# A change to a kernel

A Trainium2 kernel in raw Bass. Each change is traced through the code before it is run; then its result is given, and at the end why.

## The inputs

From the reference program:

~~~python
kernel_name = 'mk_flamingo_gated_d1_seqx_r8_2be15c'
~~~

The reference program's inputs, by name, type and shape:

~~~text
x: float32 [8, 128, 128]
ctx_1024: float32 [8, 128, 128]
g_xattn: float32 [1]
g_ffn: float32 [1]
L0_xattn_Wq: float32 [128, 128]
L0_xattn_bq: float32 [128]
L0_xattn_Wkv: float32 [128, 256]
L0_xattn_bkv: float32 [256]
L0_xattn_Wout: float32 [128, 128]
L0_xattn_bout: float32 [128]
L0_ffn_Wg: float32 [8, 128]
L0_ffn_W1: float32 [8, 512, 128]
L0_ffn_b1: float32 [8, 512]
L0_ffn_Wo: float32 [128, 256]
L0_ffn_bo: float32 [128]
~~~

## The kernel

This version passes the check below. Parts that the changes do not touch are left out, as marked.

~~~python
import concourse.bass as bass
from concourse import mybir
from contextlib import ExitStack
def flamingo_gated_block(nc, x, cT, pack1, wqkv, pack2, w1t, w1s, out):
    fp32, fp32r, u32 = mybir.dt.float32, mybir.dt.float32r, mybir.dt.uint32
    ALU, ACT, AX = mybir.AluOpType, mybir.ActivationFunctionType, mybir.AxisListType
    P, T, D = x.shape
    NH = 16
    HD = D // NH
    HG = 4
    GP = P // HG
    SCALE = float(HD) ** -0.5
    _, NE, H2 = w1t.shape
    HH = H2 // 2
    LN_EPS, TOP_EPS = 1e-5, 1e-9
    PAIRS = NE // 2
    VB = 265
    es = ExitStack()
    with es:
        def sb(name, shape, dt=fp32):
            return es.enter_context(nc.sbuf_tensor(name, shape, dt))
        def sem(name):
            return es.enter_context(nc.semaphore(name))
# ... lines 24 to 29 left out
        w1l = sb("w1l", [D, NE, H2])
        ident = pk1[:, 0:128]
        bqc, bkc, bvc = pk1[:, 129:130], pk1[:, 130:131], pk1[:, 131:132]
        gates = pk1[:, 132:134]
# ... lines 34 to 69 left out
        o_sb = sb("o_sb", [P, 2, 2 * P])
        rden = sb("rden", [P, NH])
        att = sb("att", [P, 2, D])
        attT = sb("attT", [D, 2, P])
        x1 = xs
        stats2 = sb("stats2", [P, T, 6])
        mv2 = sb("mv2", [P, T, 2])
        var2 = sb("var2", [P, T])
        rstd2 = sb("rstd2", [P, T])
        xn2 = sb("xn2", [P, 2, D])
        x_hi, x_lo = q_hi, q_lo
        RB = 4
        lg = sb("lg", [P, T, NE])
        top8 = sb("top8", [P, RB, 8])
        idx8 = sb("idx8", [P, RB, 8], u32)
        idxf = sb("idxf", [P, RB, 2])
        dif8 = sb("dif8", [P, RB, 8])
        exp8 = sb("exp8", [P, RB, 8])
        neg8 = sb("neg8", [P, RB, 8])
        sum8 = sb("sum8", [P, RB])
        s2 = sb("s2", [P, RB])
        den2 = sb("den2", [P, RB])
        r2 = sb("r2", [P, RB])
        w2 = sb("w2", [P, RB, 2])
        eq8 = sb("eq8", [P, 2, RB, NE])
        comb = sb("comb", [P, T, NE])
        scomb = sb("scomb", [P, T])
        table = sb("table", [P, 1])
        w_hi = sb("w_hi", [D, NE, H2], fp32r)
        w_lo = sb("w_lo", [D, NE, H2], fp32r)
        sig = sb("sig", [P, 3, 2, HH])
        gl = sb("gl", [P, NE - 1, HH])
        gacc = sb("gacc", [P, 2, HH])
        gsum = sb("gsum", [P, 2, HH])
        gb = sb("gb", [P, HH])
        bo_share = sb("bo_share", [P, RB, D])
        gT = sb("gT", [P, 2, 2, P])
        y = sb("y", [P, 2, D])
        ps = es.enter_context(nc.psum_tensor("ps", [P, 8, 512], fp32))
        MXB, SCB, PVB, ATB, TMB = 0, 2, 4, 5, 6
        values_at, norm_at, logits_at = ps[:, PVB, 0:2 * P], ps[:, PVB, 0:P], ps[:, PVB, 0:NE]
        turned_at, down_at = ps[:, PVB, 0:2 * P], ps[:, ATB, 0:D]
        x_loaded = [sem(f"x_loaded{n}") for n in range(3)]
        ctx_loaded = [sem(f"ctx_loaded{n}") for n in range(2)]
        w1_loaded = [sem(f"w1_loaded{n}") for n in range(4)]
        out_stored = [sem(f"out_stored{n}") for n in range(2)]
        row_loaded = [sem(f"row_loaded{n}") for n in range(2)]
        q_stacked = [sem(f"q_stacked{n}") for n in range(3)]
        k_stacked = [sem(f"k_stacked{n}") for n in range(3)]
        pack1_loaded = sem("pack1_loaded")
        pack2_loaded = sem("pack2_loaded")
        wqkv_loaded = sem("wqkv_loaded")
        pe_xn_turned = sem("pe_xn_turned")
        pe_q_projected = sem("pe_q_projected")
        pe_k_projected = sem("pe_k_projected")
        pe_v_projected = sem("pe_v_projected")
        pe_max_scores = sem("pe_max_scores")
        pe_maxima_turned = sem("pe_maxima_turned")
        pe_scores = sem("pe_scores")
        pe_values = sem("pe_values")
        pe_values_turned = sem("pe_values_turned")
        pe_attended_turned = sem("pe_attended_turned")
        pe_attention_out = sem("pe_attention_out")
        pe_value_bias = sem("pe_value_bias")
        pe_xn2_turned = sem("pe_xn2_turned")
        pe_logits = sem("pe_logits")
        pe_hidden = sem("pe_hidden")
        pe_gated_turned = sem("pe_gated_turned")
        pe_ffn_out = sem("pe_ffn_out")
        act_tanh = sem("act_tanh")
# ... lines 140 to 173 left out
        dve_routed = sem("dve_routed")
        dve_gated = sem("dve_gated")
        dve_part_sums = sem("dve_part_sums")
        dve_gated_sums = sem("dve_gated_sums")
        dve_result = sem("dve_result")
        pool_constants = sem("pool_constants")
# ... lines 180 to 187 left out
        pool_w1_low = sem("pool_w1_low")
        pool_experts_added = sem("pool_experts_added")
        pool_bias_residual = sem("pool_bias_residual")
        pool_residual = sem("pool_residual")
        block = es.enter_context(nc.Block())
        def bc(ap, n):
            return ap.unsqueeze(2).to_broadcast([ap.shape[0], ap.shape[1], n])
        def rep(ap, n):
            return ap.unsqueeze(1).to_broadcast([ap.shape[0], n, ap.shape[1]])
        def on(t):
            return 0 <= t < T
        def flat(ap):
            return ap.rearrange("d t p -> d (t p)")
        def v_heads(b, n):
            return v_pad[:, b:b + n, 0:256].rearrange("p b (k c) -> p b k c", c=GP)
        def v_slot(t, half, k):
            cells = v_pad[:, :, :].rearrange("p b c -> p (b c)")
            at = t * 2 * VB + 256 * half + GP * k
            return cells[:, at:at + GP]
        BATCH = ((0, 2), (2, 4), (4, 8))
        KB, VPB, QB, XB = (7, 6, 7), (2, 3, 7), 4, 5
        FILL = {"start": 16, "stacking": 6, "front": 2, "lead": 2, 0: (1, 3), 1: (1, 2), 2: (1, 2), 3: (1, 2), 4: (2, 2)}
        LAST = T * PAIRS - 1
        LAST_ADDED = 3
        FIRST_PAIR_SLOT = 5
        LATE = 2 * (T - FIRST_PAIR_SLOT)
        HALF_FORM = LATE
        TURN = {LATE + 6: 0, LATE + 7: 1, **{PAIRS * (t + 1) + 2: t for t in range(2, T - 1)}}
        DOWN = {LATE + 7: 0, LATE + 8: 1, **{PAIRS * (t + 1) + 3: t for t in range(2, T - 1)}}
        ROUTED = ((0, 2), (2, 4), (4, 8))
        ROUTE_STAGES = 8
        ROUTE_LAST = {LATE + 6: (0, 1), LATE + 8: (2, 3), LATE + 9: (4, 5, 6, 7)}
        def route_of(t):
            return [b for b, (t0, t1) in enumerate(ROUTED) if t0 <= t < t1][0]
        def pairs_of(i):
            first = 2 * (i - FIRST_PAIR_SLOT)
            return (first, first + 1) if FIRST_PAIR_SLOT <= i < T else ()
        def pair_bank(n):
            return (0, 6)[n % 2] if n < LATE else (2, 0, 6)[(n - LATE) % 3]
        def pair_before(n):
            return n - 2 if n < LATE else {LATE: -1, LATE + 1: LATE - 2, LATE + 2: LATE - 1}.get(n, n - 3)
        def max_bank(t, half):
            return SCB if t < 2 and half == 1 else MXB
        @block.sync
        def _(sp):
# ... lines 233 to 238 left out
            def w1_in(c):
                e = slice(2 * c, 2 * c + 2)
                sp.dma_start(w1[:, e, :], w1t[:, e, :]).then_inc(w1_loaded[c], 16)
                sp.dma_start(w1l[:, e, :], w1s[:, e, :]).then_inc(w1_loaded[c], 16)
            def stack_piece(stack, piece, part, n, signal):
                t0, t1 = BATCH[n]
                sp.dma_start(stack[piece:128:4, :, t0:t1, :].rearrange("p g t c -> p g (t c)").bitcast(fp32),
                             flat(part[:, t0:t1, :]).bitcast(fp32)).then_inc(signal[n], 16)
            def keys_stacked(n):
                sp.wait_ge(act_k_ones, n + 1)
                sp.wait_ge(act_k_high, n + 1)
                stack_piece(k_stack, 0, k_hi, n, k_stacked)
                stack_piece(k_stack, 2, k_hi, n, k_stacked)
                sp.wait_ge(dve_k_low, n + 1)
                stack_piece(k_stack, 1, k_lo, n, k_stacked)
            def queries_stacked(n):
                sp.wait_ge(pool_q_zeroed, n + 1)
                sp.wait_ge(act_q_high, n + 1)
                stack_piece(q_stack, 0, q_hi, n, q_stacked)
                stack_piece(q_stack, 1, q_hi, n, q_stacked)
                sp.wait_ge(dve_q_low, n + 1)
                stack_piece(q_stack, 2, q_lo, n, q_stacked)
            def maxima_stacked(t):
                sp.wait_ge(act_max_row, t + 1)
                sp.dma_start(q_stack[3:128:32, :, t, :].bitcast(fp32),
                             max_row[:, t % 2, :].bitcast(fp32)).then_inc(row_loaded[t % 2], 16)
# ... lines 265 to 281 left out
            for n in range(2):
                sp.wait_ge(out_stored[n], 16 * (T // 2))
        @block.gpsimd
        def _(pool):
            def queries_zeroed(n):
                t0, t1 = BATCH[n]
                nc.gpsimd.memset(q_stack[:, :, t0:t1, :].bitcast(fp32), 0.0).then_inc(pool_q_zeroed, 1)
            nc.gpsimd.memset(half_pow[:, :], -0.5).then_inc(pool_constants, 1)
            queries_zeroed(0)
            queries_zeroed(1)
            nc.gpsimd.memset(neg_max[:, :, :], 0.0).then_inc(pool_constants, 1)
            nc.gpsimd.memset(xn2[:, :, D - 1:D], 1.0).then_inc(pool_constants, 1)
            nc.gpsimd.memset(v_pad[:, T:2 * T, :], 0.0).then_inc(pool_v_zeroed, 1)
            pool.wait_ge(pool_constants, 1)
            def inverse_deviation(n):
                t0, t1 = BATCH[n]
                pool.wait_ge(dve_variances, n + 1)
                nc.gpsimd.tensor_tensor(rstd[:, t0:t1], var_eps[:, t0:t1], half_pow[:, t0:t1],
                                        ALU.pow).then_inc(pool_rstd, 1)
            def normalized(t):
                nc.gpsimd.tensor_scalar(xn[:, t, :], xs[:, t, :], mv[:, t, 0:1], rstd[:, t:t + 1], ALU.subtract,
                                        ALU.mult).then_inc(pool_xn, 1)
            def w1_centred(e):
                pool.wait_ge(w1_loaded[e // 2], 32)
                nc.gpsimd.tensor_tensor(w1[:, e, :], w1[:, e, :], w1l[:, e, :],
                                        ALU.subtract).then_inc(pool_w1_centred, 1)
            def w1_low(e):
                pool.wait_ge(act_w1_high, e + 1)
                nc.gpsimd.tensor_tensor(w_lo[:, e, :], w1[:, e, :], w_hi[:, e, :].bitcast(fp32),
                                        ALU.subtract).then_inc(pool_w1_low, 1)
            inverse_deviation(0)
            inverse_deviation(1)
            pool.wait_ge(pool_rstd, 2)
            normalized(2)
            normalized(3)
            queries_zeroed(2)
            inverse_deviation(2)
            pool.wait_ge(pool_rstd, 3)
            for t in range(4, T):
                normalized(t)
            w1_centred(0)
            w1_centred(1)
            pool.wait_ge(dve_v_zeroed, 1)
            pool.wait_ge(pool_v_zeroed, 1)
            nc.gpsimd.memset(v_heads(0, 2 * T)[:, :, :, HD:HD + 1], 1.0).then_inc(pool_v_ones, 1)
            def second_norm(t):
                pool.wait_ge(dve_variance2, t + 1)
                nc.gpsimd.tensor_tensor(rstd2[:, t:t + 1], var2[:, t:t + 1], half_pow[:, 0:1],
                                        ALU.pow).then_inc(pool_rstd2, 1)
                pool.wait_ge(pool_rstd2, t + 1)
                if t == 0:
                    pool.wait_ge(pool_constants, 3)
                if t >= 2:
                    pool.wait_ge(pe_xn2_turned, t - 1)
                nc.gpsimd.tensor_scalar(xn2[:, t % 2, 0:D - 1], x1[:, t, 0:D - 1], mv2[:, t, 0:1], rstd2[:, t:t + 1],
                                        ALU.subtract, ALU.mult).then_inc(pool_xn2, 1)
            def expert_added(t, e):
                pool.wait_ge(dve_gated, NE * t + e + 1)
                if e > 1:
                    pool.wait_ge(pool_experts_added, (NE - 3) * t + e - 1)
                nc.gpsimd.tensor_tensor(gacc[:, t % 2, :], gacc[:, t % 2, :], gl[:, e - 1, :],
                                        ALU.add).then_inc(pool_experts_added, 1)
            def pair_added(n):
                t, j = n // PAIRS, n % PAIRS
                for e in (2 * j, 2 * j + 1):
                    if 1 <= e < (NE - 2 if t < T - 1 else LAST_ADDED + 1):
                        expert_added(t, e)
            def bias_residual(b):
                t0, t1 = ROUTED[b]
                pool.wait_ge(dve_routed, ROUTE_STAGES * (b + 1))
                if b == 0:
                    pool.wait_ge(act_ffn_weights, 2)
                else:
                    pool.wait_ge(pool_bias_residual, 2 * b)
                nc.gpsimd.tensor_tensor(bo_share[:, 0:t1 - t0, :], rep(bob_t[:, :], t1 - t0),
                                        bc(scomb[:, t0:t1], D), ALU.mult).then_inc(pool_bias_residual, 1)
                pool.wait_ge(pool_bias_residual, 2 * b + 1)
                nc.gpsimd.tensor_tensor(x1[:, t0:t1, :], x1[:, t0:t1, :], bo_share[:, 0:t1 - t0, :],
                                        ALU.add).then_inc(pool_bias_residual, 1)
            for i in range(T + 1):
                if i == 1:
                    pool.wait_ge(dve_bout_scaled, 1)
                    nc.gpsimd.tensor_tensor(x1[:, :, :], xs[:, :, :], rep(bout_t[:, :], T),
                                            ALU.add).then_inc(pool_residual, 1)
                if on(i - 2):
                    second_norm(i - 2)
                if 0 <= i < NE - 2:
                    w1_centred(i + 2)
                for e in {0: (0,), 1: (1,), 2: (2,), 3: (3, 4), 4: (5,), 5: (6,), 6: (7,)}.get(i, ()):
                    w1_low(e)
                for n in pairs_of(i):
                    pair_added(n)
                if i == T - 1:
                    bias_residual(0)
            for n in range(LATE, T * PAIRS):
                if n == LATE + 2:
                    second_norm(T - 1)
                pair_added(n)
# ... lines 380 to 384 left out
        def _(act):
            act.dma_start(cts[:, 0:4], cT[:, 0:4]).then_inc(ctx_loaded[0], 16)
            act.dma_start(cts[:, 4:T], cT[:, 4:T]).then_inc(ctx_loaded[1], 16)
            def keys_high(n):
                t0, t1 = BATCH[n]
                act.wait_ge(pe_k_projected, n + 1)
                nc.scalar.activation(flat(k_hi[:, t0:t1, :]), ps[:, KB[n], 0:(t1 - t0) * P], ACT.Identity,
                                     bias=bkc).then_inc(act_k_high, 1)
            def inputs_turned(n):
                t0, t1 = BATCH[n]
                act.wait_ge(pe_xn_turned, n + 1)
                nc.scalar.copy(flat(xT[:, t0:t1, :]), ps[:, XB, 0:(t1 - t0) * P]).then_inc(act_xT, 1)
            def queries_high(n):
                t0, t1 = BATCH[n]
                act.wait_ge(pe_q_projected, n + 1)
                nc.scalar.activation(flat(q_hi[:, t0:t1, :]), ps[:, QB, 0:(t1 - t0) * P], ACT.Identity,
                                     bias=bqs[:, :]).then_inc(act_q_high, 1)
            def values_in(n):
                t0, t1 = BATCH[n]
                act.wait_ge(pe_v_projected, n + 1)
                nb = 2 * (t1 - t0)
                nc.scalar.copy(v_heads(2 * t0, nb)[:, :, :, 0:HD],
                               ps[:, VPB[n], 0:(t1 - t0) * P].rearrange("p (b k c) -> p b k c", b=nb,
                                                                       c=HD)).then_inc(act_v, 1)
            def exp(t, half):
                act.wait_ge(pe_scores, 2 * t + half + 1)
                if t >= 2:
                    act.wait_ge(pe_values, 2 * (t - 2) + half + 1)
                nc.scalar.activation(probs[:, t % 2, half, :, :], ps[:, SCB:SCB + 2, :], ACT.Exp).then_inc(act_probs, 1)
            def values_out(t):
                act.wait_ge(pe_values, 2 * (t + 1))
                if t >= 2:
                    act.wait_ge(pe_values_turned, t - 1)
                nc.scalar.copy(o_sb[:, t % 2, :], values_at).then_inc(act_values, 1)
            def x_high(t):
                if t == 0:
                    for n in range(3):
                        act.wait_ge(q_stacked[n], 48)
                act.wait_ge(pe_xn2_turned, t + 1)
                nc.scalar.copy(x_hi[:, t, :], norm_at).then_inc(act_x_high, 1)
            def maxima_row(t):
                act.wait_ge(pe_maxima_turned, t + 1)
                if t >= 2:
                    act.wait_ge(row_loaded[t % 2], 16 * (t // 2))
                nc.scalar.copy(max_row[:, t % 2, :], ps[0:NH, TMB, 0:P]).then_inc(act_max_row, 1)
            def attended_out(t):
                act.wait_ge(pe_attended_turned, t + 1)
                if t >= 2:
                    act.wait_ge(pe_attention_out, t - 1)
                nc.scalar.copy(attT[:, t % 2, :], ps[:, ATB, 0:P]).then_inc(act_attended, 1)
            def logits_out(t):
                act.wait_ge(pe_logits, t + 1)
                nc.scalar.copy(lg[:, t, :], logits_at).then_inc(act_logits, 1)
            def router_exp(b):
                act.wait_ge(dve_routed, ROUTE_STAGES * b + 2)
                n = ROUTED[b][1] - ROUTED[b][0]
                if b < 2:
                    nc.scalar.activation(exp8[:, 0:n, :], dif8[:, 0:n, :], ACT.Exp).then_inc(act_router_exp, 1)
                else:
                    nc.scalar.activation(exp8[:, 0:n, :], dif8[:, 0:n, :], ACT.Sigmoid)
                    nc.scalar.activation(neg8[:, 0:n, :], dif8[:, 0:n, :], ACT.Sigmoid,
                                         scale=-1.0).then_inc(act_router_exp, 1)
            def w1_high(e):
                act.wait_ge(pool_w1_centred, e + 1)
                nc.scalar.copy(w_hi[:, e, :], w1[:, e, :]).then_inc(act_w1_high, 1)
            def sigmoid(n):
                if n >= 3:
                    act.wait_ge(dve_gated, 2 * (n - 2))
                b = pair_bank(n)
                if n < HALF_FORM:
                    act.wait_ge(pe_hidden, n + 1)
                    nc.scalar.activation(sig[:, n % 3, :, :], ps[:, b:b + 2, HH:H2], ACT.Tanh,
                                         scale=0.5).then_inc(act_half_sigmoids, 1)
                    act.wait_ge(act_half_sigmoids, n + 1)
                    nc.scalar.activation(sig[:, n % 3, :, :], sig[:, n % 3, :, :], ACT.Copy, bias=0.5,
                                         scale=0.5).then_inc(act_sigmoids, 1)
                    return
                for k, e in enumerate(((0, 2),) if n < LAST else ((0, 1), (1, 2))):
                    act.wait_ge(pe_hidden, n + 1 + k)
                    nc.scalar.activation(sig[:, n % 3, e[0]:e[1], :], ps[:, b + e[0]:b + e[1], HH:H2],
                                         ACT.Sigmoid).then_inc(act_sigmoids, 1)
            def hidden_out(t):
                act.wait_ge(pe_gated_turned, t + 1)
                if t >= 2:
                    act.wait_ge(pe_ffn_out, t - 1)
                nc.scalar.copy(gT[:, t % 2, :, :], turned_at).then_inc(act_gated, 1)
            def keys_ones(n):
                t0, t1 = BATCH[n]
                for g in range(HG):
                    last = nc.scalar.activation(flat(k_stack[:, g, t0:t1, :]), idle[:, 0:(t1 - t0) * P], ACT.Copy,
                                                bias=1.0)
                last.then_inc(act_k_ones, 1)
# ... lines 477 to 498 left out
            nc.scalar.activation(wout_t[:, :], wout, ACT.Copy, scale=tanh_g[:, 0:1]).then_inc(act_out_weights, 1)
            nc.scalar.activation(bvl[:, :], ident, ACT.Identity, bias=bvc, scale=0.0).then_inc(act_out_weights, 1)
            maxima_row(1)
            for i in range(T):
# ... lines 503 to 510 left out
                if i == T - 1:
                    router_exp(1)
                if pairs_of(i):
                    sigmoid(pairs_of(i)[0])
                exp(i, 1)
                if on(i - 3):
# ... lines 517 to 519 left out
                if i > FIRST_PAIR_SLOT:
                    sigmoid(pairs_of(i)[1])
                if on(i - 1):
                    attended_out(i - 1)
                if on(i - 3):
                    logits_out(i - 3)
                if i == FIRST_PAIR_SLOT:
                    sigmoid(pairs_of(i)[1])
                if i == 0:
                    nc.scalar.activation(woT[:, :, :].rearrange("p k d -> p (k d)"), wo_in, ACT.Copy,
# ... lines 530 to 534 left out
            values_out(T - 1)
            for n in range(LATE, T * PAIRS):
                sigmoid(n)
                if n == LATE:
# ... lines 539 to 556 left out
        def _(dve):
            chain = [0]
            def link(ins):
                chain[0] += 1
                ins.then_inc(dve_chain, 1)
                dve.wait_ge(dve_chain, chain[0])
            def statistics(n):
                tiles = range(*BATCH[n])
                dve.wait_ge(x_loaded[n], 16)
                for t in tiles:
                    last = nc.vector.bn_stats(stats[:, t, :], xs[:, t, :])
                link(last)
                for t in tiles:
                    last = nc.vector.bn_aggr(mv[:, t, :], stats[:, t, :])
                link(last)
                nc.vector.tensor_scalar(var_eps[:, tiles[0]:tiles[-1] + 1], mv[:, tiles[0]:tiles[-1] + 1, 1],
                                        LN_EPS, None, ALU.add).then_inc(dve_variances, 1)
            def normalized(t):
                nc.vector.tensor_scalar(xn[:, t, :], xs[:, t, :], mv[:, t, 0:1], rstd[:, t:t + 1],
                                        ALU.subtract, ALU.mult).then_inc(dve_xn, 1)
            def keys_low(n):
                t0, t1 = BATCH[n]
                dve.wait_ge(act_k_high, n + 1)
                nc.vector.scalar_tensor_tensor(flat(k_lo[:, t0:t1, :]), ps[:, KB[n], 0:(t1 - t0) * P], bkc,
                                               flat(k_hi[:, t0:t1, :]).bitcast(fp32), ALU.add,
                                               ALU.subtract).then_inc(dve_k_low, 1)
            def queries_low(n):
                t0, t1 = BATCH[n]
                dve.wait_ge(act_q_high, n + 1)
                nc.vector.scalar_tensor_tensor(flat(q_lo[:, t0:t1, :]), ps[:, QB, 0:(t1 - t0) * P], bqs[:, :],
                                               flat(q_hi[:, t0:t1, :]).bitcast(fp32), ALU.add,
                                               ALU.subtract).then_inc(dve_q_low, 1)
            def maxima(t, half):
                dve.wait_ge(pe_max_scores, 2 * t + half + 1)
                b = max_bank(t, half)
                if half == 0 and t >= 2:
                    dve.wait_ge(pe_maxima_turned, t - 1)
                if half == 0 and t == 0:
                    dve.wait_ge(pool_constants, 3)
                nc.vector.tensor_reduce(neg_max[:, t % 2, 8 * half:8 * half + 8].rearrange("p (b g) -> p b g", b=2),
                                        ps[:, b:b + 2, :].rearrange("p b (g j) -> p b g j", g=HG),
                                        AX.X, ALU.max, negate=True).then_inc(dve_maxima, 1)
            def attended(t):
                dve.wait_ge(pe_values_turned, t + 1)
                o = ps[:, ATB, 0:2 * P].rearrange("p (k c) -> p k c", c=GP)[:, :, 0:2 * (HD + 1)].rearrange(
                    "p k (h c) -> p k h c", h=2)
                rd = rden[:, :].rearrange("p (k h) -> p k h", h=2)
                if t >= 2:
                    dve.wait_ge(pe_attended_turned, t - 1)
                link(nc.vector.reciprocal(rd, o[:, :, :, HD]))
                nc.vector.tensor_tensor(att[:, t % 2, :].rearrange("p (k h c) -> p k h c", h=2, c=HD),
                                        o[:, :, :, 0:HD], rd.unsqueeze(3).to_broadcast([P, NH // 2, 2, HD]),
                                        ALU.mult).then_inc(dve_attended, 1)
            def residual(t):
                dve.wait_ge(pe_attention_out, t + 1)
                if t == 0:
                    dve.wait_ge(pool_residual, 1)
                nc.vector.tensor_tensor(x1[:, t, :], ps[:, ATB, 0:D], x1[:, t, :], ALU.add).then_inc(dve_x1, 1)
                dve.wait_ge(dve_x1, t + 1)
                link(nc.vector.bn_stats(stats2[:, t, :], x1[:, t, :]))
                link(nc.vector.bn_aggr(mv2[:, t, :], stats2[:, t, :]))
                nc.vector.tensor_scalar(var2[:, t:t + 1], mv2[:, t, 1:2], LN_EPS, None,
                                        ALU.add).then_inc(dve_variance2, 1)
            def x_low(t):
                dve.wait_ge(act_x_high, t + 1)
                nc.vector.tensor_tensor(x_lo[:, t, :], norm_at, x_hi[:, t, :].bitcast(fp32),
                                        ALU.subtract).then_inc(dve_x_low, 1)
            def route(b, stages):
                t0, t1 = ROUTED[b]
                n = t1 - t0
                for k in stages:
# ... lines 628 to 638 left out
                    elif k == 2:
                        dve.wait_ge(act_router_exp, b + 1)
                        if b == 2:
                            link(nc.vector.reciprocal(neg8[:, 0:n, :], neg8[:, 0:n, :]))
                            link(nc.vector.tensor_tensor(exp8[:, 0:n, :], exp8[:, 0:n, :], neg8[:, 0:n, :], ALU.mult))
                        nc.vector.tensor_reduce(sum8[:, 0:n], exp8[:, 0:n, :], AX.X, ALU.add)
                        nc.vector.tensor_copy(idxf[:, 0:n, :], idx8[:, 0:n, 0:2])
                        last = nc.vector.tensor_tensor(s2[:, 0:n], exp8[:, 0:n, 0], exp8[:, 0:n, 1], ALU.add)
                    elif k == 3:
                        for c in range(2):
                            nc.vector.tensor_tensor(eq8[:, c, 0:n, :], rep(iota8, n), bc(idxf[:, 0:n, c], NE),
                                                    ALU.is_equal)
                        last = nc.vector.scalar_tensor_tensor(den2[:, 0:n], sum8[:, 0:n], TOP_EPS, s2[:, 0:n],
                                                              ALU.mult, ALU.add)
                    elif k == 4:
                        last = nc.vector.reciprocal(r2[:, 0:n], den2[:, 0:n])
                    elif k == 5:
                        last = nc.vector.tensor_tensor(w2[:, 0:n, :], exp8[:, 0:n, 0:2], bc(r2[:, 0:n], 2), ALU.mult)
                    elif k == 6:
                        nc.vector.tensor_tensor(scomb[:, t0:t1], w2[:, 0:n, 0], w2[:, 0:n, 1], ALU.add)
                        for c in range(2):
                            last = nc.vector.tensor_tensor(eq8[:, c, 0:n, :], eq8[:, c, 0:n, :],
                                                           bc(w2[:, 0:n, c], NE), ALU.mult)
                    else:
                        last = nc.vector.tensor_tensor(comb[:, t0:t1, :], eq8[:, 0, 0:n, :], eq8[:, 1, 0:n, :],
                                                       ALU.add)
                    last.then_inc(dve_routed, 1)
            def gated(n):
                t = n // PAIRS
                if n % PAIRS == 0:
                    dve.wait_ge(dve_routed, ROUTE_STAGES * (route_of(t) + 1))
                for e in (2 * (n % PAIRS), 2 * (n % PAIRS) + 1):
                    if n < LAST or e < NE - 1:
                        dve.wait_ge(act_sigmoids, n + 1)
                    else:
                        dve.wait_ge(act_sigmoids, n + 2)
                    if e == 0:
                        dst = gacc[:, t % 2, :]
                        if t >= 2:
                            dve.wait_ge(dve_gated_sums, t - 1)
                    else:
                        dst = gl[:, e - 1, :]
                        if t >= 1 and e < NE - 2:
                            dve.wait_ge(pool_experts_added, (NE - 3) * (t - 1) + e)
                    nc.vector.scalar_tensor_tensor(dst, ps[:, pair_bank(n) + e % 2, 0:HH], comb[:, t, e:e + 1],
                                                   sig[:, n % 3, e % 2, :], ALU.mult,
                                                   ALU.mult).then_inc(dve_gated, 1)
                    if n == LAST and e == NE - 2:
                        dve.wait_ge(pool_experts_added, (NE - 3) * t + LAST_ADDED)
                        dve.wait_ge(dve_part_sums, T)
                        nc.vector.tensor_tensor(gb[:, :], gb[:, :], gacc[:, t % 2, :],
                                                ALU.add).then_inc(dve_part_sums, 1)
                if n == LAST - 1 or (n < LAST and n % PAIRS == PAIRS - 1):
                    dve.wait_ge(dve_gated, 2 * (n + 1))
                    nc.vector.tensor_tensor(gb[:, :], gl[:, e - 2, :], gl[:, e - 1, :],
                                            ALU.add).then_inc(dve_part_sums, 1)
            def experts_sum(t):
                if t >= 2:
                    dve.wait_ge(pe_gated_turned, t - 1)
                if t < T - 1:
                    dve.wait_ge(dve_part_sums, t + 1)
                    dve.wait_ge(pool_experts_added, (NE - 3) * (t + 1))
                    nc.vector.tensor_tensor(gsum[:, t % 2, :], gb[:, :], gacc[:, t % 2, :],
                                            ALU.add).then_inc(dve_gated_sums, 1)
                else:
                    dve.wait_ge(dve_part_sums, T + 1)
                    link(nc.vector.tensor_tensor(gb[:, :], gb[:, :], gl[:, NE - 3, :], ALU.add))
                    dve.wait_ge(dve_gated, NE * T)
                    nc.vector.tensor_tensor(gsum[:, t % 2, :], gb[:, :], gl[:, NE - 2, :],
                                            ALU.add).then_inc(dve_gated_sums, 1)
            def result(t):
                dve.wait_ge(pool_bias_residual, 2 * (route_of(t) + 1))
                dve.wait_ge(pe_ffn_out, t + 1)
                if t >= 2:
                    dve.wait_ge(out_stored[t % 2], 16 * (t // 2))
                nc.vector.tensor_tensor(y[:, t % 2, :], down_at, x1[:, t, :], ALU.add).then_inc(dve_result, 1)
            nc.vector.memset(idle[:, :], 0.0).then_inc(dve_idle_zeroed, 1)
            nc.vector.memset(v_pad[:, 0:T, :], 0.0).then_inc(dve_v_zeroed, 1)
            statistics(0)
            dve.wait_ge(wqkv_loaded, 16)
            nc.vector.tensor_scalar(wqs[:, :], wproj[:, 0:D], SCALE, None, ALU.mult).then_inc(dve_wq_scaled, 1)
            dve.wait_ge(pool_rstd, 1)
            normalized(0)
            normalized(1)
            dve.wait_ge(pack1_loaded, 16)
            nc.vector.tensor_scalar(bqs[:, :], bqc, SCALE, None, ALU.mult).then_inc(dve_bq_scaled, 1)
            statistics(1)
            keys_low(0)
            dve.wait_ge(dve_bq_scaled, 1)
            queries_low(0)
            statistics(2)
            keys_low(1)
            queries_low(1)
            dve.wait_ge(pack2_loaded, 16)
            link(nc.vector.tensor_tensor(wgc[:, :], wg_in, wg_last, ALU.subtract))
            link(nc.vector.tensor_copy(wg_hi[:, :], wgc[:, :]))
            nc.vector.tensor_tensor(wg_lo[:, :], wgc[:, :], wg_hi[:, :].bitcast(fp32),
                                    ALU.subtract).then_inc(dve_router_weights, 1)
            for t in range(2):
                maxima(t, 0)
                maxima(t, 1)
            keys_low(2)
            maxima(2, 0)
            queries_low(2)
            for i in range(T):
                if on(i - 2):
                    residual(i - 2)
                if i == FIRST_PAIR_SLOT:
                    route(0, range(0, 2))
                if i == T - 1:
                    route(1, range(0, 2))
                if on(i + 2):
                    maxima(i + 2, 1)
                if i == 0:
                    dve.wait_ge(pe_value_bias, 1)
                    nc.vector.scalar_tensor_tensor(bout_t[:, :], boutb, tanh_g[:, 0:1], ps[:, ATB, 0:D], ALU.mult,
                                                   ALU.add).then_inc(dve_bout_scaled, 1)
                if i > FIRST_PAIR_SLOT:
                    if pairs_of(i)[0] % PAIRS == 0:
                        experts_sum(pairs_of(i)[0] // PAIRS - 1)
                    gated(pairs_of(i)[0])
                if on(i - 1):
                    attended(i - 1)
                if i == FIRST_PAIR_SLOT:
                    route(0, range(2, ROUTE_STAGES))
                    gated(pairs_of(i)[0])
                if on(i - 3):
                    x_low(i - 3)
                if i == T - 1:
                    route(1, range(2, ROUTE_STAGES))
                if on(i + 3):
                    maxima(i + 3, 0)
                if pairs_of(i):
                    gated(pairs_of(i)[1])
            residual(T - 2)
            for n in range(LATE, T * PAIRS):
                if n == LATE:
                    attended(T - 1)
                if n == LATE + 2:
                    residual(T - 1)
                    x_low(T - 2)
                if n - 1 in DOWN:
                    result(DOWN[n - 1])
                gated(n)
                if n == LATE:
                    x_low(T - 3)
                if n % PAIRS == 0:
                    experts_sum(n // PAIRS - 1)
                if n == LATE + 4:
                    x_low(T - 1)
                if n in ROUTE_LAST:
                    route(2, ROUTE_LAST[n])
            experts_sum(T - 1)
            result(T - 2)
            result(T - 1)
        @block.tensor
        def _(pe):
            mm = nc.tensor.matmul
            def keys(n):
                t0, t1 = BATCH[n]
                if n == 0:
                    pe.wait_ge(wqkv_loaded, 16)
                    pe.wait_ge(ctx_loaded[0], 16)
                if n == 2:
                    pe.wait_ge(ctx_loaded[1], 16)
                    pe.wait_ge(dve_k_low, 1)
                mm(ps[:, KB[n], 0:(t1 - t0) * P], wproj[:, D:2 * D], flat(cts[:, t0:t1, :]), start=True,
                   stop=True).then_inc(pe_k_projected, 1)
            def values(n):
                t0, t1 = BATCH[n]
                if n == 2:
                    pe.wait_ge(dve_k_low, 3)
                for t in range(t0, t1):
                    last = mm(ps[:, VPB[n], (t - t0) * P:(t - t0 + 1) * P], cts[:, t, :], wproj[:, 2 * D:3 * D],
                              start=True, stop=True)
                last.then_inc(pe_v_projected, 1)
            def inputs_turned(n):
                t0, t1 = BATCH[n]
                if n == 0:
                    pe.wait_ge(pack1_loaded, 16)
                    pe.wait_ge(dve_xn, 2)
                else:
                    pe.wait_ge(pool_xn, t1 - 2)
                    pe.wait_ge(act_xT, n)
                for t in range(t0, t1):
                    last = nc.tensor.transpose(ps[:, XB, (t - t0) * P:(t - t0 + 1) * P], xn[:, t, :], ident)
                last.then_inc(pe_xn_turned, 1)
            def queries(n):
                t0, t1 = BATCH[n]
                pe.wait_ge(act_xT, n + 1)
                if n == 0:
                    pe.wait_ge(dve_wq_scaled, 1)
                else:
                    pe.wait_ge(dve_q_low, n)
                mm(ps[:, QB, 0:(t1 - t0) * P], wqs[:, :], flat(xT[:, t0:t1, :]), start=True,
                   stop=True).then_inc(pe_q_projected, 1)
            def max_scores(t, half):
# ... lines 836 to 843 left out
                elif n >= 2:
                    pe.wait_ge(dve_maxima, n - 1 if n < 5 else n)
                o = max_bank(t, half)
                for g in range(HG):
# ... lines 848 to 852 left out
            def maxima_turned(t):
                pe.wait_ge(dve_maxima, 2 * (t + 1))
                if t == 0:
                    pe.wait_ge(dve_k_low, 2)
                else:
                    pe.wait_ge(act_max_row, t)
                nc.tensor.transpose(ps[:, TMB, 0:P], neg_max[:, t % 2, :], ident).then_inc(pe_maxima_turned, 1)
            def scores(t, half):
                n = 2 * t + half
                if n >= 1:
                    pe.wait_ge(act_probs, n)
                else:
                    pe.wait_ge(dve_maxima, 4)
                if half == 0:
# ... lines 867 to 873 left out
            def weighted(t, half):
                pe.wait_ge(act_probs, 2 * t + half + 1)
                if half == 0:
                    if t == 0:
                        pe.wait_ge(pool_v_ones, 1)
                        pe.wait_ge(dve_q_low, 3)
                    else:
                        pe.wait_ge(act_values, t)
                    if t >= 3:
                        pe.wait_ge(act_logits, t - 2)
                for gp in range(2):
                    for r in range(HG):
                        last = mm(ps[GP * r:GP * (r + 1), PVB, P * gp:P * (gp + 1)], v_slot(t, half, HG * gp + r),
                                  probs[:, t % 2, half, gp, P * r:P * (r + 1)], start=(half == 0 and gp == 0),
                                  stop=(half == 1 and gp == 1))
                last.then_inc(pe_values, 1)
            def values_turned(t):
                pe.wait_ge(act_values, t + 1)
                if t == 0:
                    pe.wait_ge(dve_bout_scaled, 1)
                else:
                    pe.wait_ge(dve_x1, t)
                for k in range(2):
                    last = nc.tensor.transpose(ps[:, ATB, P * k:P * (k + 1)], o_sb[:, t % 2, P * k:P * (k + 1)], ident)
                last.then_inc(pe_values_turned, 1)
            def attended_turned(t):
                pe.wait_ge(dve_attended, t + 1)
                nc.tensor.transpose(ps[:, ATB, 0:P], att[:, t % 2, :], ident).then_inc(pe_attended_turned, 1)
            def attention_out(t):
                pe.wait_ge(act_attended, t + 1)
                mm(ps[:, ATB, 0:D], attT[:, t % 2, :], wout_t[:, :], start=True,
                   stop=True).then_inc(pe_attention_out, 1)
            def second_norm_turned(t):
                pe.wait_ge(act_values, min(t + 3, T))
                if t >= 1:
                    pe.wait_ge(act_logits, t)
                pe.wait_ge(pool_xn2, t + 1)
                nc.tensor.transpose(norm_at, xn2[:, t % 2, :], ident).then_inc(pe_xn2_turned, 1)
            def logits(t):
                pe.wait_ge(dve_x_low, t + 1)
                if t == 0:
                    pe.wait_ge(dve_router_weights, 1)
                mm(logits_at, x_hi[:, t, :], wg_hi[:, :], start=True, stop=False)
                mm(logits_at, x_hi[:, t, :], wg_lo[:, :], start=False, stop=False)
                mm(logits_at, x_lo[:, t, :], wg_hi[:, :], start=False, stop=True).then_inc(pe_logits, 1)
            def experts(n):
                t, j = n // PAIRS, n % PAIRS
                if j == 0:
                    pe.wait_ge(dve_x_low, t + 1)
                if n == 0:
                    pe.wait_ge(dve_maxima, 2 * T)
                if n == 1:
                    pe.wait_ge(act_max_row, T)
                    pe.wait_ge(dve_k_low, 3)
                if n == LATE:
                    pe.wait_ge(act_probs, 2 * T)
                if pair_before(n) >= 0:
                    pe.wait_ge(dve_gated, 2 * (pair_before(n) + 1))
                if t == 0:
                    pe.wait_ge(pool_w1_low, 2 * j + 2)
                for e in (2 * j, 2 * j + 1):
                    o = ps[:, pair_bank(n) + e % 2, :]
                    mm(o, x_hi[:, t, :], w_hi[:, e, :], start=True, stop=False)
                    mm(o, x_hi[:, t, :], w_lo[:, e, :], start=False, stop=False)
                    last = mm(o, x_lo[:, t, :], w_hi[:, e, :], start=False, stop=True)
                    if n == LAST and e % 2 == 0:
                        last.then_inc(pe_hidden, 1)
                last.then_inc(pe_hidden, 1)
            def down(t):
                pe.wait_ge(act_gated, t + 1)
                if t >= 1:
                    pe.wait_ge(dve_result, t)
                else:
                    pe.wait_ge(act_ffn_weights, 1)
                    pe.wait_ge(dve_x1, T)
                for k in range(2):
                    last = mm(down_at, gT[:, t % 2, k, :], woT[:, k, :], start=(k == 0), stop=(k == 1))
                last.then_inc(pe_ffn_out, 1)
            def turn(t):
                pe.wait_ge(dve_gated_sums, t + 1)
                if t == 0:
                    pe.wait_ge(act_logits, T)
                else:
                    pe.wait_ge(act_gated, t)
                for k in range(2):
                    last = nc.tensor.transpose(turned_at[:, P * k:P * (k + 1)], gsum[:, t % 2, P * k:P * (k + 1)], ident)
                last.then_inc(pe_gated_turned, 1)
            def keep_busy(n, bank):
                for _ in range(n):
                    mm(ps[:, bank, :], idle[:, 0:P], idle[:, :], start=True, stop=True)
            pe.wait_ge(dve_idle_zeroed, 1)
            keep_busy(FILL["start"], XB)
            keys(0)
            inputs_turned(0)
            values(0)
            queries(0)
            keys(1)
            values(1)
            inputs_turned(1)
            queries(1)
            pe.wait_ge(act_xT, 2)
            keep_busy(FILL["stacking"], XB)
            max_scores(0, 0)
            max_scores(0, 1)
            keys(2)
            keep_busy(FILL["front"], XB)
            max_scores(1, 0)
            maxima_turned(0)
            max_scores(1, 1)
            inputs_turned(2)
            max_scores(2, 0)
            queries(2)
            maxima_turned(1)
            keep_busy(FILL["lead"], SCB)
            for i in range(T):
                scores(i, 0)
                if on(i - 2):
                    attention_out(i - 2)
# ... lines 992 to 996 left out
                if i == 0:
                    values(2)
                    pe.wait_ge(act_out_weights, 2)
                    mm(ps[:, ATB, 0:D], bvl[:, :], wout_t[:, :], start=True, stop=True).then_inc(pe_value_bias, 1)
                if on(i + 2) and i < FIRST_PAIR_SLOT:
                    max_scores(i + 2, 1)
                if pairs_of(i):
                    experts(pairs_of(i)[0])
                else:
                    if i == 0:
                        pe.wait_ge(act_v, 3)
# ... lines 1008 to 1017 left out
                if i > FIRST_PAIR_SLOT:
                    experts(pairs_of(i)[1])
                elif i < FIRST_PAIR_SLOT:
                    keep_busy(FILL[i][1], KB[2])
# ... lines 1022 to 1025 left out
                if i == FIRST_PAIR_SLOT:
                    experts(pairs_of(i)[1])
            attention_out(T - 2)
            weighted(T - 1, 0)
            weighted(T - 1, 1)
            for n in range(LATE, T * PAIRS):
                experts(n)
                if n == LATE:
# ... lines 1034 to 1053 left out
def kernel(**inputs):
# ... lines 1055 to 1059 left out
    T, P, D = x.shape
    Wkv, bkv = f["L0_xattn_Wkv"], f["L0_xattn_bkv"]
    W1, b1, Wo, Wg = f["L0_ffn_W1"], f["L0_ffn_b1"], f["L0_ffn_Wo"], f["L0_ffn_Wg"]
    NE, H2, _ = W1.shape
# ... lines 1064 to 1098 left out
    args = [nc.dram_tensor(n, a.shape, mybir.dt.from_np(a.dtype), kind="ExternalInput").ap()
            for n, a in arrays.items()]
    out = nc.dram_tensor("out", (T, P, D), mybir.dt.float32, kind="ExternalOutput").ap()
# ... lines 1102 to 1105 left out
~~~

## The check

Each version is built for the chip and then run in the instruction-level simulator with its race detector on. The run must end, and the outputs must be finite and agree with the reference within bounds. A version can fail by a data race, a semaphore race, a deadlock, NaN or inf, wrong values, a read of memory that it has not written, or a refusal by the build. The simulator fills memory that was never written with NaN and refuses most reads of bytes that still belong to an earlier tile. The race detector takes semaphore waits and drains, with what follows from them, as order. Queue order serves between TensorE's matmuls and transposes, except in the row-tile case below; on another engine it does not order a compute instruction's write after an earlier compute instruction's read, whatever the distance. It also counts as data races, when nothing orders them, two engines on one PSUM bank and 32-partition quadrant, reads included; two matmuls from different row tiles of one tiling mode into one bank and quadrant; and two Pool instructions in which different Q7 cores both read or both write the same 16 partitions, the cores being counted from each operand's start partition. A wait on an engine's compute instruction covers its earlier compute instructions. Most reads of SBUF or PSUM bytes last written under another tensor's name are refused, padding included.

## Change 1, to the kernel above

~~~diff
--- before.py
+++ after.py
@@ -100,7 +100,7 @@
         sig = sb("sig", [P, 3, 2, HH])
         gl = sb("gl", [P, NE - 1, HH])
         gacc = sb("gacc", [P, 2, HH])
-        gsum = sb("gsum", [P, 2, HH])
+        gsum = sb("gsum", [P, HH])
         gb = sb("gb", [P, HH])
         bo_share = sb("bo_share", [P, RB, D])
         gT = sb("gT", [P, 2, 2, P])
@@ -338,13 +338,13 @@
             def expert_added(t, e):
                 pool.wait_ge(dve_gated, NE * t + e + 1)
                 if e > 1:
-                    pool.wait_ge(pool_experts_added, (NE - 3) * t + e - 1)
+                    pool.wait_ge(pool_experts_added, (NE - 1) * t + e - 1)
                 nc.gpsimd.tensor_tensor(gacc[:, t % 2, :], gacc[:, t % 2, :], gl[:, e - 1, :],
                                         ALU.add).then_inc(pool_experts_added, 1)
             def pair_added(n):
                 t, j = n // PAIRS, n % PAIRS
                 for e in (2 * j, 2 * j + 1):
-                    if 1 <= e < (NE - 2 if t < T - 1 else LAST_ADDED + 1):
+                    if 1 <= e < (NE if t < T - 1 else LAST_ADDED + 1):
                         expert_added(t, e)
             def bias_residual(b):
                 t0, t1 = ROUTED[b]
@@ -675,37 +675,29 @@
                     if e == 0:
                         dst = gacc[:, t % 2, :]
                         if t >= 2:
-                            dve.wait_ge(dve_gated_sums, t - 1)
+                            dve.wait_ge(pe_gated_turned, t - 1)
                     else:
                         dst = gl[:, e - 1, :]
-                        if t >= 1 and e < NE - 2:
-                            dve.wait_ge(pool_experts_added, (NE - 3) * (t - 1) + e)
+                        if t >= 1:
+                            dve.wait_ge(pool_experts_added, (NE - 1) * (t - 1) + e)
                     nc.vector.scalar_tensor_tensor(dst, ps[:, pair_bank(n) + e % 2, 0:HH], comb[:, t, e:e + 1],
                                                    sig[:, n % 3, e % 2, :], ALU.mult,
                                                    ALU.mult).then_inc(dve_gated, 1)
                     if n == LAST and e == NE - 2:
-                        dve.wait_ge(pool_experts_added, (NE - 3) * t + LAST_ADDED)
-                        dve.wait_ge(dve_part_sums, T)
+                        dve.wait_ge(pool_experts_added, (NE - 1) * t + LAST_ADDED)
+                        dve.wait_ge(dve_part_sums, 1)
                         nc.vector.tensor_tensor(gb[:, :], gb[:, :], gacc[:, t % 2, :],
                                                 ALU.add).then_inc(dve_part_sums, 1)
-                if n == LAST - 1 or (n < LAST and n % PAIRS == PAIRS - 1):
+                if n == LAST - 1:
                     dve.wait_ge(dve_gated, 2 * (n + 1))
                     nc.vector.tensor_tensor(gb[:, :], gl[:, e - 2, :], gl[:, e - 1, :],
                                             ALU.add).then_inc(dve_part_sums, 1)
             def experts_sum(t):
-                if t >= 2:
-                    dve.wait_ge(pe_gated_turned, t - 1)
-                if t < T - 1:
-                    dve.wait_ge(dve_part_sums, t + 1)
-                    dve.wait_ge(pool_experts_added, (NE - 3) * (t + 1))
-                    nc.vector.tensor_tensor(gsum[:, t % 2, :], gb[:, :], gacc[:, t % 2, :],
-                                            ALU.add).then_inc(dve_gated_sums, 1)
-                else:
-                    dve.wait_ge(dve_part_sums, T + 1)
-                    link(nc.vector.tensor_tensor(gb[:, :], gb[:, :], gl[:, NE - 3, :], ALU.add))
-                    dve.wait_ge(dve_gated, NE * T)
-                    nc.vector.tensor_tensor(gsum[:, t % 2, :], gb[:, :], gl[:, NE - 2, :],
-                                            ALU.add).then_inc(dve_gated_sums, 1)
+                dve.wait_ge(dve_part_sums, 2)
+                link(nc.vector.tensor_tensor(gb[:, :], gb[:, :], gl[:, NE - 3, :], ALU.add))
+                dve.wait_ge(dve_gated, NE * T)
+                nc.vector.tensor_tensor(gsum[:, :], gb[:, :], gl[:, NE - 2, :],
+                                        ALU.add).then_inc(dve_gated_sums, 1)
             def result(t):
                 dve.wait_ge(pool_bias_residual, 2 * (route_of(t) + 1))
                 dve.wait_ge(pe_ffn_out, t + 1)
@@ -754,8 +746,6 @@
                     nc.vector.scalar_tensor_tensor(bout_t[:, :], boutb, tanh_g[:, 0:1], ps[:, ATB, 0:D], ALU.mult,
                                                    ALU.add).then_inc(dve_bout_scaled, 1)
                 if i > FIRST_PAIR_SLOT:
-                    if pairs_of(i)[0] % PAIRS == 0:
-                        experts_sum(pairs_of(i)[0] // PAIRS - 1)
                     gated(pairs_of(i)[0])
                 if on(i - 1):
                     attended(i - 1)
@@ -782,8 +772,6 @@
                 gated(n)
                 if n == LATE:
                     x_low(T - 3)
-                if n % PAIRS == 0:
-                    experts_sum(n // PAIRS - 1)
                 if n == LATE + 4:
                     x_low(T - 1)
                 if n in ROUTE_LAST:
@@ -950,13 +938,18 @@
                     last = mm(down_at, gT[:, t % 2, k, :], woT[:, k, :], start=(k == 0), stop=(k == 1))
                 last.then_inc(pe_ffn_out, 1)
             def turn(t):
-                pe.wait_ge(dve_gated_sums, t + 1)
+                if t < T - 1:
+                    pe.wait_ge(pool_experts_added, (NE - 1) * (t + 1))
+                    whole = gacc[:, t % 2, :]
+                else:
+                    pe.wait_ge(dve_gated_sums, 1)
+                    whole = gsum[:, :]
                 if t == 0:
                     pe.wait_ge(act_logits, T)
                 else:
                     pe.wait_ge(act_gated, t)
                 for k in range(2):
-                    last = nc.tensor.transpose(turned_at[:, P * k:P * (k + 1)], gsum[:, t % 2, P * k:P * (k + 1)], ident)
+                    last = nc.tensor.transpose(turned_at[:, P * k:P * (k + 1)], whole[:, P * k:P * (k + 1)], ident)
                 last.then_inc(pe_gated_turned, 1)
             def keep_busy(n, bank):
                 for _ in range(n):
~~~

### Trace

Step 1. The diff in order.
- `gsum` goes from `[P, 2, HH]` to `[P, HH]`.
- `expert_added`: the wait on `pool_experts_added` goes from `(NE - 3) * t` to `(NE - 1) * t`, buffers `gacc`, `gl`.
- `pair_added`: the range of e goes to NE for every tile but the last.
- `gated`, e == 0: the wait before writing `gacc[:, t % 2, :]` moves from `dve_gated_sums` to `pe_gated_turned`, value t - 1.
- `gated`, e > 0: the wait before writing `gl` covers every e, counted by NE - 1.
- `gated` tail: `gb` is written only at LAST - 1 and LAST; `dve_part_sums` then counts 1, 2.
- `experts_sum` keeps only the last tile's form; two call sites go.
- `turn` reads `gacc` for t < T - 1, waiting on `pool_experts_added`, and `gsum` for the last tile.

Step 2. Constants. `w1_in` loads pairs of experts under four semaphores, and `iota8` is compared over NE, so NE = 8 and PAIRS = 4. BATCH and ROUTED end at 8, so T = 8. LATE = 2 * (8 - 5) = 6 and LAST = 31. TURN is {12: 0, 13: 1, 14: 2, 18: 3, 22: 4, 26: 5, 30: 6}.

Step 3. Pool counts. For t < 7, e runs 1 to 7, seven additions per tile. Before tile t the count is 7t, so the addition of e = 2 in tile 0 waits for 1, e = 7 waits for 6; in tile 3, e = 2 waits for 22, which is the count after its e = 1. The last tile adds e = 1, 2, 3, giving 49 + 3 = 52, the value `(NE - 1) * t + LAST_ADDED`. Each addition also waits `dve_gated, NE * t + e + 1`, which covers the write of `gl` slot e - 1 and the earlier write of `gacc`. The counts agree.

Step 4. Can `gl` be overwritten before Pool has read it? In tile 1 the write for e waits `pool_experts_added` at e, the e-th addition of tile 0. For e = 7 that is 7, added by `pair_added(3)` in Pool's i = 6 slot, after `dve_gated` reaches 8. DVE reaches `gated(7)` later, at n = 7 of its late loop. Closed by `dve.wait_ge(pool_experts_added, (NE - 1) * (t - 1) + e)`, and it raises no cycle of its own.

Step 5. The first `gacc` reuse. `gacc` has two slots, so tile 2 reuses tile 0's. Its first write is in `gated(8)`: t = 2, e = 0, and the new line is `dve.wait_ge(pe_gated_turned, t - 1)`, value 1. As a data hazard this is right, because `turn(0)` now reads `gacc[:, 0, :]`. Question: can `turn(0)` finish while DVE stands at `gated(8)`?

Step 6. What `turn(0)` needs. It waits `pool_experts_added` at 7, which step 3 supplies, and then `pe.wait_ge(act_logits, T)`, value 8. `act_logits` is incremented in `logits_out(t)`, which waits `pe_logits, t + 1`. `pe_logits` is incremented once per `logits(t)`, and `logits(7)` waits `dve_x_low` at 8.

Step 7. Where DVE issues the `x_low` calls. In the main loop, `on(i - 3)` for i = 3 to 7 gives tiles 0 to 4. In the late loop, n = 6 gives `x_low(T - 3)`, tile 5, and n = 8 gives `x_low(T - 2)`, tile 6, before `gated(8)`. Tile 7 comes from `if n == LATE + 4: x_low(T - 1)`, which is n = 10 and is issued after `gated(10)`. So when DVE reaches `gated(8)`, `dve_x_low` can be at most 7.

Step 8. DVE's stream is in order (the Trainium skill's PSUM page calls the VectorE queue strict FIFO), and the blocked wait stands ahead of `gated(9)`, `gated(10)` and `x_low(7)`. The chain closes: `gated(8)` waits for `turn(0)`; `turn(0)` waits for `act_logits` 8; that waits for `logits(7)`; that waits for `x_low(7)`; that is queued on DVE behind `gated(8)`.

Step 9. Could another turn supply the first increment? `pe_gated_turned` appears only in `turn`. `turn(1)` and later wait `act_gated` at t ≥ 1, and `act_gated` comes from `hidden_out`, which itself waits `pe_gated_turned, t + 1`, at least 1. No other turn can come first. The call sites of `turn` and `hidden_out` are left out, but the conclusion does not depend on their positions.

Step 10. A second cycle agrees. `experts(11)` has `pair_before` 8 and waits `dve_gated` at 18, the end of `gated(8)`. If the left-out loop issues `turn(0)` at TURN's n = 12, PE stops there as well. This one rests partly on unseen lines and is not needed.

Step 11. Did the old wait have this cycle? Before the change `gated(8)` waited `dve_gated_sums` at 1, incremented on DVE by `experts_sum(0)` at i = 7 (pair 4 is a multiple of PAIRS), well before n = 8. The old line therefore asked nothing of PE here, and copying into `gsum` is what freed `gacc` early.

Step 12. The rest, briefly. `gb` is first written at LAST - 1 from `gl[:, 5, :]` and `gl[:, 6 - 1 + 0, :]`.

Step 13. Correction to step 12: at n = 30, e ends as 5, so the operands are `gl[:, 3, :]` and `gl[:, 4, :]`, experts 4 and 5. `gacc` then brings 0 to 3, `gl[:, 5, :]` expert 6 and `gl[:, 6, :]` expert 7: all eight once. `dve_part_sums` goes 1 and then 2, matching `experts_sum`. `gsum` is written once and read by `turn(7)` after `dve_gated_sums` 1. The transpose's operand `gacc` is fp32 in SBUF, legal for TensorE. None of this tail is reached.

Step 14. Anything failing earlier? Up to `gated(8)` the changed accesses are the Pool additions and the `gl` writes of tile 1, ordered as in steps 3 and 4. Tile 1's `gacc` slot is fresh. No earlier race or bad read shows in the printed lines.

Step 15. Weighing. The cycle of steps 5 to 9 holds on every schedule, since it is made of in-order streams and semaphore counts alone. The forecast is that DVE stops at n = 8 on `pe_gated_turned`, with the other engines waiting behind it, and the run never ends.

Verdict before the run: it deadlocks (chance of passing: 2 in 100).

### Result

The version deadlocked.

~~~text
DeadlockException: Deadlock detected!
simulate(): machine quiescent with 25 timeline(s) still parked — deadlock:
  core 0 I-1061: parked on SemWait { wait: SyncWait { sync_type: semaphore, id: 137, ant_name: Some("pe_gated_turned"), wait_mode: sem_ge_imm, wait_value: Some(1), wait_reg: None }, receive_overhead_ns: 7 }
  core 0 I-119: parked on SemWait { wait: SyncWait { sync_type: semaphore, id: 178, ant_name: Some("dve_result"), wait_mode: sem_ge_imm, wait_value: Some(1), wait_reg: None }, receive_overhead_ns: 0 }
  core 0 I-2066: parked on SemWait { wait: SyncWait { sync_type: semaphore, id: 175, ant_name: Some("dve_gated"), wait_mode: sem_ge_imm, wait_value: Some(18), wait_reg: None }, receive_overhead_ns: 29 }
[cut]
~~~

## Trying a fix

Steps 5 to 8 found it: `pe_gated_turned` at 1 is `gated(8)`'s new wait; `dve_gated` at 18 is `experts(11)` from step 10; `dve_result` at 1 follows; the rest is cut. A third `gacc` slot defers reuse past `x_low(T - 1)`, keeping the direct reads.

~~~diff
--- before.py
+++ after.py
@@ -100,5 +100,5 @@
         sig = sb("sig", [P, 3, 2, HH])
         gl = sb("gl", [P, NE - 1, HH])
-        gacc = sb("gacc", [P, 2, HH])
+        gacc = sb("gacc", [P, 3, HH])
         gsum = sb("gsum", [P, HH])
         gb = sb("gb", [P, HH])
@@ -340,5 +340,5 @@
                 if e > 1:
                     pool.wait_ge(pool_experts_added, (NE - 1) * t + e - 1)
-                nc.gpsimd.tensor_tensor(gacc[:, t % 2, :], gacc[:, t % 2, :], gl[:, e - 1, :],
+                nc.gpsimd.tensor_tensor(gacc[:, t % 3, :], gacc[:, t % 3, :], gl[:, e - 1, :],
                                         ALU.add).then_inc(pool_experts_added, 1)
             def pair_added(n):
@@ -674,7 +674,7 @@
                         dve.wait_ge(act_sigmoids, n + 2)
                     if e == 0:
-                        dst = gacc[:, t % 2, :]
-                        if t >= 2:
-                            dve.wait_ge(pe_gated_turned, t - 1)
+                        dst = gacc[:, t % 3, :]
+                        if t >= 3:
+                            dve.wait_ge(pe_gated_turned, t - 2)
                     else:
                         dst = gl[:, e - 1, :]
@@ -687,5 +687,5 @@
                         dve.wait_ge(pool_experts_added, (NE - 1) * t + LAST_ADDED)
                         dve.wait_ge(dve_part_sums, 1)
-                        nc.vector.tensor_tensor(gb[:, :], gb[:, :], gacc[:, t % 2, :],
+                        nc.vector.tensor_tensor(gb[:, :], gb[:, :], gacc[:, t % 3, :],
                                                 ALU.add).then_inc(dve_part_sums, 1)
                 if n == LAST - 1:
@@ -941,5 +941,5 @@
                 if t < T - 1:
                     pe.wait_ge(pool_experts_added, (NE - 1) * (t + 1))
-                    whole = gacc[:, t % 2, :]
+                    whole = gacc[:, t % 3, :]
                 else:
                     pe.wait_ge(dve_gated_sums, 1)
~~~

Tile 2 takes a fresh slot. The first reuse is `gated(12)`, waiting for `turn(0)`; `x_low(T - 1)` stands earlier, at n = 10. The value t - 2 counts `turn(t - 3)`, the slot's last reader. The third slot takes the room that `gsum` gave up. The remaining risk is the left-out place of `turn`, likely at n = 12 by `TURN`, plus the last tile's sums, which have not run yet. Chance of passing: 88 in 100.

The patched version passed the check.

The pass bears out the third slot as a cure: the program ends with right values, and direct reads by `turn` stay. Slot reuse still waits for TensorE, later than with two slots. The run settles the placement of `turn`, which the forecast guessed, only as far as ending; no chip run was made. "`dve_gated` at 18 is `experts(11)`" is too definite: `sigmoid(11)` and Pool's `expert_added(2, 1)` wait for 18 too.

## Why change 1 failed

A wait cannot end when its increment needs an instruction queued behind it on the same engine. The cycle here follows from the code's counts and the strict VectorE FIFO of the Trainium skill's PSUM page. Before the change, `experts_sum(0)` added `gb` and the `gacc` slot into `gsum` and so released the slot on VectorE itself, with no wait for a `turn`; only from t = 2 on did `experts_sum(t)` wait, for `turn(t - 2)`. A chip would hang too (not run).

The trace in hindsight. The forecast was right, and steps 5 to 9 decided it. Recounted: 7 additions per tile but 3 in the last, 52 for the last wait, `dve_x_low` at most 7 at n = 8; these hold.

Step 12 is false: "`gl[:, 5, :]` and `gl[:, 6 - 1 + 0, :]`"; at n = 30 the operands are `gl[:, 3, :]` and `gl[:, 4, :]`, as step 13 itself corrects. Step 9's "`pe_gated_turned` appears only in `turn`" is true of the increments alone, since `gated` and `hidden_out` wait on it; its argument needs only the increments.

Step 10 rested on the left-out `turn` call site; the parked 18 fits its cycle but does not prove it. Steps 5 to 9 did not need that site. The failing version never reached the tail of step 13; the patched version ran it and passed.

To carry over. When a wait is new or moved, as where a buffer's release moves from the writer's own engine to a consumer on another, follow every wait ahead of its increment back and see whether one needs an instruction queued behind the new wait; for a buffer, then recount the slots.
